# A change to a kernel

A Trainium2 kernel in raw Bass. Each change is traced through the code before it is run; then its result is given, and at the end why.

## The inputs

From the reference program:

~~~python
kernel_name = 'mk_adaln_attn_ffn_d1_seqx_r8_6647e6'
~~~

The reference program's inputs, by name, type and shape:

~~~text
x: float32 [4, 256, 128]
fside_Bx1x1024x16_0: float32 [4, 1, 128, 16]
cond_1024: float32 [4, 128]
L0_cond_W: float32 [128, 128]
L0_cond_fc_bias: float32 [128]
L0_attn_Wq: float32 [128, 1024]
L0_attn_Wkv: float32 [128, 2048]
L0_attn_Wo: float32 [1024, 128]
L0_attn_bo: float32 [128]
L0_attn_rel_emb: float32 [129, 64]
L0_cond2_W_z: float32 [128, 128]
L0_cond2_U_z: float32 [128, 128]
L0_cond2_C_z: float32 [128, 128]
L0_cond2_b_z: float32 [128]
L0_cond2_W_r: float32 [128, 128]
L0_cond2_U_r: float32 [128, 128]
L0_cond2_C_r: float32 [128, 128]
L0_cond2_b_r: float32 [128]
L0_cond2_W: float32 [128, 128]
L0_cond2_U: float32 [128, 128]
L0_cond2_C: float32 [128, 128]
L0_cond2_b: float32 [128]
L0_ffn_gate_w: float32 [8, 128]
L0_ffn_w_gate: float32 [8, 64, 128]
L0_ffn_w_up: float32 [8, 64, 128]
L0_ffn_w_down: float32 [8, 128, 64]
~~~

## The kernel

This version passes the check below.

~~~python
from contextlib import ExitStack
import concourse.bass as bass
from concourse import mybir
F32 = mybir.dt.float32
F16 = mybir.dt.float16
BF16 = mybir.dt.bfloat16
U32 = mybir.dt.uint32
ALU = mybir.AluOpType
ACT = mybir.ActivationFunctionType
B, T, D = 4, 256, 128
RANK = 16
HEADS, DH = 16, 64
PAIRS = HEADS // 2
INNER = HEADS * DH
POS = 64
RELS = 2 * POS + 1
SCALE = DH ** -0.5
EXPERTS, HID = 8, 64
LOWEST = 3.0e38
SPLIT = 4096.0
CT = 32
CHUNKS = T // CT
ROWS = CT * B
UNITS = CHUNKS * 4 * B
QUADS = UNITS // 4
EW = T + CT - 1
PITCH = EW + 1
E_RING, SKEW_RING, POS_RING, Q_RING, Z_RING = 3, 4, 12, 8, 3
LEAD = 22
PREP_LEAD = 32
PROJ_LAG = 17
WIDE = 60
FILLER = 512
TILES = B * T // 128
JOBS = (("q", 0, 0), ("q", 1, 1), ("rel", 0, 2), ("k", 0, 3), ("k", 1, 0), ("A", 0, 1), ("A", 1, 2), ("A", 2, 3), ("A", 3, 0),
        ("R", 0, 7), ("R", 1, 6), ("R", 2, 5), ("R", 3, 4), ("R", 4, 1), ("R", 5, 2),
        ("v", 0, 3), ("v", 1, 0), ("y", 0, 7), ("y", 1, 6), ("B", 0, 2), ("B", 1, 3), ("B", 2, 0), ("B", 3, 7))
def build(nc, x, side, cond, w_cond, fc_bias, wq, wkv, wo, bo, rel,
          w_z, u_z, c_z, b_z, w_r, u_r, c_r, b_r, w_c, u_c, c_c, b_c,
          gate_w, w_gate, w_up, w_down, out):
    with ExitStack() as ctx:
        def sb(name, shape, dt=F32):
            return ctx.enter_context(nc.sbuf_tensor(name, shape, dt))
        def sem(name):
            return ctx.enter_context(nc.semaphore(name))
        bank = [ctx.enter_context(nc.psum_tensor(f"bank{i}", [128, 512], F32)) for i in range(8)]
        skew = nc.dram_tensor("skew", (SKEW_RING, 128, 4, PITCH), F32, kind="Internal").ap()
        ident = sb("ident", [128, 128])
        flip = sb("flip", [128, 128])
        iota = sb("iota", [128, EXPERTS])
        zeros = sb("zeros", [128, 512], F16)
        x_nat = sb("x_nat", [128, B * T // 128, D])
        f_nat = sb("f_nat", [128, B, RANK])
        cond_nat = sb("cond_nat", [B, D])
        w_nat = sb("w_nat", [128, D])
        rel_nat = sb("rel_nat", [128, 2, DH])
        cols = sb("cols", [128, 5])
        wq_sb = sb("wq_sb", [128, INNER])
        wkv_sb = sb("wkv_sb", [128, 2 * INNER])
        wo_sb = sb("wo_sb", [128, PAIRS, D])
        wx = sb("wx", [128, 3, D])
        wu = sb("wu", [128, 3, D])
        wc = sb("wc", [128, 3, D])
        gate_nat = sb("gate_nat", [EXPERTS, D])
        ffn_nat = sb("ffn_nat", [128, 3, 512])
        xT = sb("xT", [128, B * T])
        wT = sb("wT", [128, D])
        condT = sb("condT", [128, B])
        ybias = sb("ybias", [128, B])
        fT = sb("fT", [RANK, B, 128])
        mix = sb("mix", [128, B, D])
        yT = sb("yT", [128, B * T])
        yc = sb("yc", [128, CHUNKS, B, CT])
        y_nat = sb("y_nat", [128, B * T // 128, D])
        relT = sb("relT", [128, RELS])
        wqT = sb("wqT", [128, PAIRS, D])
        wkT = sb("wkT", [128, PAIRS, D])
        wvT = sb("wvT", [128, PAIRS, D])
        qk = sb("qk", [128, HEADS, D])
        qr = sb("qr", [128, HEADS, RELS])
        vo = sb("vo", [128, HEADS, D])
        far = sb("far", [128, CHUNKS, HEADS])
        qp = sb("qp", [128, Q_RING, B, CT, 4])
        e_sb = sb("e_sb", [128, E_RING, 4, PITCH])
        pos = sb("pos", [128, POS_RING, T])
        s_sb = sb("s_sb", [128, 2, T])
        p_sb = sb("p_sb", [128, 2, T])
        pt_sb = sb("pt_sb", [128, 2, T])
        z_sb = sb("z_sb", [128, Z_RING, 4, B, CT])
        nmax = sb("nmax", [128, 8])
        rsum = sb("rsum", [128, 8])
        rinv = sb("rinv", [128, 8])
        x1T = sb("x1T", [128, T, B])
        vbias = sb("vbias", [128, 3, B])
        up32 = sb("up32", [128, D])
        parts = sb("parts", [128, 3, D], BF16)
        uw = sb("uw", [128, 3, D], BF16)
        u32 = sb("u32", [128, 2, D])
        uc = sb("uc", [128, D])
        trz = sb("trz", [128, 2, 2, B])
        st = {n: sb(n, [128, 2, WIDE if dt == F16 else B], dt) for n, dt in (
            ("hh", F32), ("q8", F32), ("b1", F16), ("b8", F32), ("b2", F16), ("z8", F32), ("g8", F32))}
        h0 = sb("h0", [128, 1, B])
        hist = sb("hist", [128, T, B])
        ffnT = sb("ffnT", [128, 3, 512])
        gateT = sb("gateT", [128, EXPERTS])
        lg = sb("lg", [128, EXPERTS])
        top = sb("top", [128, 8])
        idx = sb("idx", [128, 8], U32)
        idxf = sb("idxf", [128, 1])
        rw = sb("rw", [128, 1])
        rw2 = sb("rw2", [128, 1])
        act_pad = sb("act_pad", [128, 1])
        pad = sb("pad", [128, 4])
        mask = sb("mask", [128, EXPERTS])
        gm = sb("gm", [128, EXPERTS, HID])
        um = sb("um", [128, EXPERTS, HID])
        th = sb("th", [128, EXPERTS, HID])
        sg = sb("sg", [128, EXPERTS, HID])
        aT = sb("aT", [128, 4, 128])
        y_out = sb("y_out", [128, D])
        ld = {n: sem(f"ld_{n}") for n in ("x", "cond", "rel", "wq", "wkv", "wo", "gru", "ffn")}
        consts, zeros_ok = sem("consts"), sem("zeros_ok")
        setup_pe, setup_act, setup_dve = sem("setup_pe"), sem("setup_act"), sem("setup_dve")
        job_pe, job_act, job_dve = sem("job_pe"), sem("job_act"), sem("job_dve")
        yc_ok, far_done, far_ok = sem("yc_ok"), sem("far_done"), sem("far_ok")
        vb_done, vb_ok, u_self, u_ok = sem("vb_done"), sem("vb_ok"), sem("u_self"), sem("u_ok")
        pr_done, fill_ok = sem("pr_done"), sem("fill_ok")
        e_act, e_dve, q_act, q_dve = sem("e_act"), sem("e_dve"), sem("q_act"), sem("q_dve")
        e_stored = [sem(f"e_stored{i}") for i in range(SKEW_RING)]
        pos_in = [sem(f"pos_in{i}") for i in range(POS_RING)]
        s_done, s_ready, p_ready, rinv_ok, pn_ok = sem("s_done"), sem("s_ready"), sem("p_ready"), sem("rinv_ok"), sem("pn_ok")
        t_done, pt_ok, v_done, z_ok = sem("t_done"), sem("pt_ok"), sem("v_done"), sem("z_ok")
        pj_done, pj_all, x1_ready = sem("pj_done"), sem("pj_all"), sem("x1_ready")
        gru_init, bits_set, seed_ok = sem("gru_init"), sem("bits_set"), sem("seed_ok")
        r_pre, z_pre, c_pre = sem("r_pre"), sem("z_pre"), sem("c_pre")
        tr_ok, tz_ok, hh_ok = sem("tr_ok"), sem("tz_ok"), sem("hh_ok")
        q8_ok, z8_ok, b8_ok, b1_ok, b2_ok = sem("q8_ok"), sem("z8_ok"), sem("b8_ok"), sem("b1_ok"), sem("b2_ok")
        g8_ok, d8_ok = sem("g8_ok"), sem("d8_ok")
        w_done, w_ok = sem("w_done"), sem("w_ok")
        lg_done, g_done, u_done, at_done, y_done = sem("lg_done"), sem("g_done"), sem("u_done"), sem("at_done"), sem("y_done")
        lg_ok, top_ok, idx_ok, idxf_ok, rwt_ok, mask_ok = (sem(n) for n in ("lg_ok", "top_ok", "idx_ok", "idxf_ok", "rwt_ok", "mask_ok"))
        gm_ok, um_ok, th_ok, sg_ok, ah_ok, aT_ok, y_ok = (sem(n) for n in ("gm_ok", "um_ok", "th_ok", "sg_ok", "ah_ok", "aT_ok", "y_ok"))
        stored = sem("stored")
        block = ctx.enter_context(nc.Block())
        col = lambda v: v.rearrange("(p a) -> p a", a=1)
        yc2 = yc[:, :, :, :].rearrange("p c b t -> p c (b t)")
        qp2 = qp[:, :, :, :, :].rearrange("p q b t h -> p q b (t h)")
        qp3 = qp[:, :, :, :, :].rearrange("p q b t h -> p q (b t) h")
        z2 = z_sb[:, :, :, :, :].rearrange("p q h b t -> p q h (b t)")
        x1f = x1T[:, :, :].rearrange("p t b -> p (t b)")
        hf = hist[:, :, :].rearrange("p t b -> p (t b)")
        def job_heads(kind, a):
            if kind == "R":
                return [a % 2 + 2 * h for h in range(3 * (a // 2), min(PAIRS, 3 * (a // 2) + 3))]
            return [a % 2 + 2 * h for h in range(4 * (a // 2), 4 * (a // 2) + 4)]
        def job_move(copy, kind, a, src):
            if kind in ("q", "k", "v"):
                return copy({"q": wqT, "k": wkT, "v": wvT}[kind][:, 4 * a:4 * a + 4, :].rearrange("p u d -> p (u d)"), src[:, :])
            if kind == "rel":
                return copy(relT[:, 0:2 * POS], src[:, 0:2 * POS])
            if kind == "y":
                return copy(y_nat[:, 4 * a:4 * a + 4, :].rearrange("p u d -> p (u d)"), src[:, :])
            heads = job_heads(kind, a)
            n = RELS if kind == "R" else D
            return copy({"A": qk, "R": qr, "B": vo}[kind][:, heads[0]:heads[-1] + 1:2, :],
                        src[:, 0:n * len(heads)].rearrange("p (h d) -> p h d", d=n))
        def x_bank(duo):
            return bank[1] if duo < PREP_LEAD // 2 and duo % 2 else bank[4]
        def e_move(copy, duo):
            q, h, c0 = duo // 2, 2 * (duo % 2), duo // 8 * CT
            at, k0, k1 = max(0, c0 - CT), max(0, CT - c0), min(2 * POS, EW + CT - c0)
            return copy(e_sb[:, q % E_RING, h:h + 2, at:at + k1 - k0],
                        x_bank(duo)[:, 0:256].rearrange("p (h k) -> p h k", h=2)[:, :, k0:k1])
        def q_move(copy, duo):
            q, h = duo // 2, 2 * (duo % 2)
            return copy(qp3[:, q % Q_RING, :, h:h + 2], x_bank(duo)[:, 256:512].rearrange("p (h n) -> p n h", h=2))
        def by_act(duo):
            return duo // 2 + 1 if duo < PREP_LEAD // 2 else duo + 1 - PREP_LEAD // 4
        def by_dve(duo):
            return min((duo + 1) // 2, PREP_LEAD // 4)
        def s_bank(n):
            return bank[7] if n < LEAD and n % 2 else bank[2]
        def t_bank(n):
            return bank[0] if n < LEAD - 1 and n % 2 else bank[3]
        def z_part(n):
            return bank[6][:, 256:384] if n < LEAD - 2 else bank[3][:, 256:384]
        def pre(gate, c, k, n=B):
            at = (256 if gate == 2 else 0) + c % 2 * 128 + k * B
            return bank[0 if gate == 0 else 1][:, at:at + n]
        @block.sync
        def _(sp):
            sp.dma_start(x_nat[:, :, :], x.rearrange("b (a p) d -> p (b a) d", p=128)).then_inc(ld["x"], 16)
            sp.dma_start(f_nat[:, :, :], side.rearrange("b a p r -> p (b a) r")).then_inc(ld["cond"], 16)
            for e in range(2):
                sp.dma_start(rel_nat[:, e, :], rel[0:128, :]).then_inc(ld["rel"], 16)
                sp.dma_start(relT[e * DH:(e + 1) * DH, 2 * POS:RELS], rel[2 * POS:RELS, :].rearrange("a d -> d a")).then_inc(ld["rel"], 16)
            sp.wait_ge(ld["wkv"], 16)
            sp.dma_start(wo_sb[:, :, :], wo.rearrange("(u p) d -> p u d", p=128)).then_inc(ld["wo"], 16)
            sp.dma_start(cols[:, 1:2], col(bo)).then_inc(ld["gru"], 16)
            for k, (w_, u_, c_, b_) in enumerate(((w_r, u_r, c_r, b_r), (w_z, u_z, c_z, b_z), (w_c, u_c, c_c, b_c))):
                sp.dma_start(cols[:, k + 2:k + 3], col(b_)).then_inc(ld["gru"], 16)
                sp.dma_start(wc[:, k, :], c_).then_inc(ld["gru"], 16)
                sp.dma_start(wx[:, k, :], w_).then_inc(ld["gru"], 16)
                sp.dma_start(wu[:, k, :], u_).then_inc(ld["gru"], 16)
            def load_ffn():
                sp.dma_start(gate_nat[:, :], gate_w).then_inc(ld["ffn"], 16)
                for j, w_ in enumerate((w_gate, w_up)):
                    sp.dma_start(ffn_nat[:, j, :].rearrange("p (a d) -> p a d", a=4),
                                 w_.rearrange("e n d -> (e n) d").rearrange("(a p) d -> p a d", p=128)).then_inc(ld["ffn"], 16)
                sp.dma_start(ffn_nat[:, 2, :].rearrange("p (e n) -> p e n", e=EXPERTS),
                             w_down.rearrange("e d n -> d e n")).then_inc(ld["ffn"], 16)
            def skew_quad(q):
                sp.wait_ge(e_act, by_act(2 * q + 1))
                sp.wait_ge(e_dve, by_dve(2 * q + 1))
                sp.wait_ge(fill_ok, q + 1)
                for n in range(4 * (q - SKEW_RING), 4 * (q - SKEW_RING) + 4):
                    if n >= 0:
                        sp.wait_ge(pos_in[n % POS_RING], 16 * (n // POS_RING + 1))
                sp.dma_start(skew[q % SKEW_RING, :, :, 0:EW], e_sb[:, q % E_RING, :, 0:EW]).then_inc(e_stored[q % SKEW_RING], 16)
            def unskew_unit(n):
                q, b = n // 4, n % 4
                if b == 0:
                    sp.wait_ge(e_stored[q % SKEW_RING], 16 * (q // SKEW_RING + 1))
                if n >= POS_RING:
                    sp.wait_ge(s_ready, n - POS_RING + 1)
                src = skew[q % SKEW_RING]
                src = bass.AP(tensor=src.tensor, offset=src.offset + b * CT * 4 * PITCH + CT - 1,
                              ap=[[4 * PITCH - 1, CT], [PITCH, 4], [1, T]])
                sp.dma_start(pos[:, n % POS_RING, :], src).then_inc(pos_in[n % POS_RING], 16)
            def store(tau):
                sp.wait_ge(y_ok, tau + 1)
                sp.dma_start(out[:, tau * CT:(tau + 1) * CT, :].rearrange("b t d -> t b d"), y_out[:, :]).then_inc(stored, 16)
            for q in range(QUADS):
                skew_quad(q)
                for b in range(4):
                    unskew_unit(4 * q + b)
                if q == 4:
                    load_ffn()
                if q >= 15 and (q - 15) % 4 == 0:
                    store((q - 15) // 4)
            for tau in range(5, TILES):
                store(tau)
            sp.wait_ge(stored, 16 * TILES)
        @block.gpsimd
        def _(pool):
            pool.memset(ident[:, :], 0.0).then_inc(consts, 1)
            pool.memset(flip[:, :], 0.0).then_inc(consts, 1)
            pool.wait_ge(consts, 2)
            pool.affine_select(out=ident[:, :], in_=ident[:, :], compare_op=ALU.not_equal, fill=1.0,
                               base=0, pattern=[[-1, 128]], channel_multiplier=1).then_inc(consts, 1)
            pool.affine_select(out=flip[:, :], in_=flip[:, :], compare_op=ALU.not_equal, fill=1.0,
                               base=-127, pattern=[[1, 128]], channel_multiplier=1).then_inc(consts, 1)
            for e in range(EXPERTS):
                pool.memset(iota[:, e:e + 1], float(e))
            pool.memset(zeros[:, :], 0.0).then_inc(zeros_ok, 1)
            pool.wait_ge(setup_act, 6)
            for c in range(CHUNKS):
                pool.tensor_copy(yc[:, c, :, :], yT[:, :].rearrange("p (b t) -> p b t", b=B)[:, :, c * CT:(c + 1) * CT]).then_inc(yc_ok, 1)
            def fill(q):
                c0 = q // 4 * CT
                if q >= E_RING:
                    pool.wait_ge(e_stored[(q - E_RING) % SKEW_RING], 16 * ((q - E_RING) // SKEW_RING + 1))
                pool.wait_ge(e_act, by_act(2 * q + 1))
                pool.wait_ge(e_dve, by_dve(2 * q + 1))
                left, right = max(0, c0 - CT), max(0, T - 2 * CT - 1 - c0)
                ins = None
                if left:
                    pool.wait_ge(far_ok, 1)
                    ins = pool.tensor_copy(e_sb[:, q % E_RING, :, 0:left],
                                           far[:, q // 4, 4 * (q % 4):4 * (q % 4) + 4].unsqueeze(2).broadcast_to([128, 4, left]))
                if right:
                    ins = pool.tensor_copy(e_sb[:, q % E_RING, :, EW - right:EW],
                                           e_sb[:, q % E_RING, :, EW - right - 1:EW - right].broadcast_to([128, 4, right]))
                ins.then_inc(fill_ok, 1)
            def normalize(n):
                pool.wait_ge(rinv_ok, n + 1)
                pool.tensor_scalar(p_sb[:, n % 2, :], p_sb[:, n % 2, :], rinv[:, n % 8:n % 8 + 1], None, ALU.mult).then_inc(pn_ok, 1)
            for q in range(4):
                fill(q)
            pool.wait_ge(ld["gru"], 208)
            pool.tensor_copy(parts[:, 0, :], wu[:, 0, :]).then_inc(u_self, 1)
            pool.wait_ge(u_self, 1)
            pool.tensor_tensor(up32[:, :], wu[:, 0, :], parts[:, 0, :], ALU.subtract).then_inc(u_self, 1)
            pool.wait_ge(u_self, 2)
            pool.tensor_copy(parts[:, 1, :], up32[:, :]).then_inc(u_self, 1)
            pool.wait_ge(u_self, 3)
            pool.tensor_tensor(parts[:, 2, :], up32[:, :], parts[:, 1, :], ALU.subtract).then_inc(u_self, 1)
            for j in range(2):
                pool.tensor_scalar(u32[:, j, :], wu[:, j, :], 0.5 / SPLIT, None, ALU.mult).then_inc(u_ok, 1)
            pool.tensor_scalar(uc[:, :], wu[:, 2, :], 0.25 / SPLIT, None, ALU.mult).then_inc(u_ok, 1)
            pool.wait_ge(u_self, 4)
            pool.tensor_scalar(uw[:, :, :], parts[:, :, :], -0.25 / SPLIT, None, ALU.mult).then_inc(u_ok, 1)
            for n in range(LEAD):
                if n >= 1:
                    normalize(n - 1)
                if n < 16 and n % 4 == 3:
                    fill(4 + n // 4)
            def tile_stage(tau, k):
                if k == 18:
                    pool.wait_ge(th_ok, 2 * tau + 2)
                    pool.wait_ge(gm_ok, 2 * tau + 2)
                    pool.tensor_tensor(sg[:, :, :], th[:, :, :], gm[:, :, :], ALU.mult).then_inc(sg_ok, 1)
                    pool.wait_ge(sg_ok, 3 * tau + 1)
                    pool.tensor_tensor(sg[:, :, :], sg[:, :, :], gm[:, :, :], ALU.add).then_inc(sg_ok, 1)
                if k == 20:
                    pool.wait_ge(um_ok, 2 * tau + 2)
                    pool.wait_ge(sg_ok, 3 * tau + 2)
                    pool.wait_ge(at_done, 2 * tau)
                    pool.tensor_tensor(um[:, :, :], sg[:, :, :], um[:, :, :], ALU.mult).then_inc(ah_ok, 1)
                    pool.memset(pad[:, 3:4], 0.0).then_inc(sg_ok, 1)
            for s in range(T // 2):
                n = LEAD + s - 1
                if n < UNITS:
                    normalize(n)
                m = PREP_LEAD + s - 1
                if s and m < UNITS and m % 4 == 3:
                    fill(m // 4)
                if s >= CT // 2:
                    tile_stage(s // (CT // 2) - 1, 2 * s % CT)
            for k in range(CT):
                tile_stage(TILES - 1, k)
        @block.tensor
        def _(pe):
            def mm(o, w_, x_, start=True, stop=True):
                return pe.matmul(o, w_, x_, start=start, stop=stop, skip_group_check=True)
            def job(j):
                kind, a, at_bank = JOBS[j]
                o = bank[at_bank]
                for last in range(j):
                    if JOBS[last][2] == at_bank and last % 2 == 0:
                        pe.wait_ge(job_act, last // 2 + 1)
                    elif JOBS[last][2] == at_bank:
                        pe.wait_ge(job_dve, last // 2 + 1)
                if kind == "R" and at_bank >= 4:
                    pe.wait_ge(setup_act, 10 - at_bank)
                if kind in ("q", "k", "v"):
                    w_ = wq_sb if kind == "q" else wkv_sb
                    at = (4 * a + (PAIRS if kind == "v" else 0)) * 128
                    for i in range(4):
                        ins = pe.transpose(o[:, i * 128:(i + 1) * 128], w_[:, at + i * 128:at + (i + 1) * 128], ident[:, :])
                elif kind == "rel":
                    ins = pe.transpose(o[:, 0:128], rel_nat[:, :, :].rearrange("p a d -> p (a d)"), flip[:, :])
                elif kind == "y":
                    for i in range(4):
                        ins = pe.transpose(o[:, i * 128:(i + 1) * 128], yT[:, (4 * a + i) * 128:(4 * a + i + 1) * 128], ident[:, :])
                else:
                    for i, h in enumerate(job_heads(kind, a)):
                        half = slice(h % 2 * DH, h % 2 * DH + DH)
                        if kind == "A":
                            ins = mm(o[:, i * D:(i + 1) * D], wqT[half, h // 2, :], wkT[half, h // 2, :])
                        elif kind == "R":
                            ins = mm(o[:, i * RELS:(i + 1) * RELS], wqT[half, h // 2, :], relT[half, :])
                        else:
                            ins = mm(o[:, i * D:(i + 1) * D], wvT[half, h // 2, :], wo_sb[half, h // 2, :])
                ins.then_inc(job_pe, 1)
            pe.wait_ge(consts, 4)
            pe.wait_ge(ld["x"], 16)
            for s in range(2):
                for k in range(4):
                    ins = pe.transpose(bank[s][:, k * 128:(k + 1) * 128], x_nat[:, s * 4 + k, :], ident[:, :])
                ins.then_inc(setup_pe, 1)
            pe.wait_ge(ld["cond"], 64)
            pe.transpose(bank[2][:, 0:128], w_nat[:, :], ident[:, :])
            pe.transpose(bank[2][:, 128:128 + B], cond_nat[:, :], ident[0:B, 0:B]).then_inc(setup_pe, 1)
            for b in range(B):
                ins = pe.transpose(bank[3][0:RANK, b * 128:(b + 1) * 128], f_nat[:, b, :], ident[:, :])
            ins.then_inc(setup_pe, 1)
            pe.wait_ge(ld["wq"], 16)
            pe.wait_ge(setup_dve, 1)
            job(0)
            pe.wait_ge(setup_act, 2)
            for b in range(B):
                ins = mm(bank[5][:, b * 128:(b + 1) * 128], fT[:, b, :], fT[:, b, :])
            ins.then_inc(setup_pe, 1)
            pe.wait_ge(setup_dve, 2)
            job(1)
            pe.wait_ge(ld["rel"], 64)
            job(2)
            pe.wait_ge(setup_dve, 5)
            for b in range(B):
                mm(bank[7 - b][:, 0:T], mix[:, b, :], xT[:, b * T:(b + 1) * T]).then_inc(setup_pe, 1)
            pe.wait_ge(ld["wkv"], 16)
            job(3)
            job(4)
            pe.wait_ge(job_act, 3)
            pe.wait_ge(job_dve, 2)
            for j in range(5, 19):
                job(j)
            pe.wait_ge(job_act, 8)
            pe.wait_ge(job_dve, 7)
            def prep(m):
                c, h, duo, e = m // HEADS, m % HEADS, m // 2, m % 2
                if e == 0:
                    before = duo - 2 if duo <= PREP_LEAD // 2 else duo - 1
                    if before >= 0 and (before % 2 == 0 or before >= PREP_LEAD // 2):
                        pe.wait_ge(e_act, by_act(before))
                        pe.wait_ge(q_act, by_act(before))
                    elif before >= 0:
                        pe.wait_ge(e_dve, by_dve(before))
                        pe.wait_ge(q_dve, by_dve(before))
                    if h == 0:
                        pe.wait_ge(yc_ok, c + 1)
                o = x_bank(duo)
                mm(o[:, e * 128:(e + 1) * 128], yc2[:, c, :], qr[:, h, 0:2 * POS])
                ins = mm(o[:, 256 + e * 128:256 + (e + 1) * 128], qk[:, h, :], yc2[:, c, :])
                if e == 1:
                    ins.then_inc(pr_done, 1)
            def scores(n):
                q, b = n // 4, n % 4
                pe.wait_ge(q_act, by_act(2 * q + 1))
                pe.wait_ge(q_dve, by_dve(2 * q + 1))
                if n >= 2:
                    pe.wait_ge(s_ready, n - 1 if n <= LEAD else n)
                mm(s_bank(n)[:, 0:T], qp2[:, q % Q_RING, b, :], yT[:, b * T:(b + 1) * T]).then_inc(s_done, 1)
            def transposes(n):
                pe.wait_ge(pn_ok, n + 1)
                if n < LEAD - 1 and n >= 2:
                    pe.wait_ge(pt_ok, n - 1)
                if n >= LEAD - 1:
                    pe.wait_ge(z_ok, n)
                for r in range(2):
                    ins = pe.transpose(t_bank(n)[:, r * 128:(r + 1) * 128], p_sb[:, n % 2, r * 128:(r + 1) * 128], ident[:, :])
                ins.then_inc(t_done, 1)
            def values(n):
                b = n % 4
                pe.wait_ge(pt_ok, n + 1)
                if n >= 1:
                    pe.wait_ge(z_ok, n)
                for r in range(2):
                    ins = mm(z_part(n), y_nat[:, 2 * b + r, :], pt_sb[:, n % 2, r * 128:(r + 1) * 128], start=(r == 0), stop=(r == 1))
                ins.then_inc(v_done, 1)
            def project(m):
                q, h = m // 4, m % HEADS
                if m % 4 == 0:
                    pe.wait_ge(z_ok, m + 4)
                if h == 0 and m:
                    pe.wait_ge(x1_ready, m // HEADS)
                mm(bank[5][:, 0:128], vo[:, h, :], z2[:, q % Z_RING, m % 4, :], start=(h == 0), stop=(h == HEADS - 1)).then_inc(pj_done, 1)
            for m in range(4):
                prep(m)
            pe.wait_ge(ld["wo"], 16)
            pe.wait_ge(job_act, 9)
            pe.wait_ge(job_dve, 8)
            job(19)
            job(20)
            for m in range(4, 8):
                prep(m)
            job(21)
            job(22)
            for m in range(8, HEADS):
                prep(m)
            pe.wait_ge(yc_ok, CHUNKS)
            pe.wait_ge(job_act, 10)
            for c in range(CHUNKS):
                ins = mm(bank[6][:, c * HEADS:(c + 1) * HEADS], yc2[:, c, :], qr[:, :, 2 * POS])
            ins.then_inc(far_done, 1)
            pe.wait_ge(ld["gru"], 208)
            for k in range(3):
                ins = mm(bank[5][:, 4 * k:4 * k + 4], wc[:, k, :], condT[:, :])
            ins.then_inc(vb_done, 1)
            pe.wait_ge(job_act, 12)
            pe.wait_ge(job_dve, 11)
            pe.wait_ge(far_ok, 1)
            for n in range(LEAD):
                scores(n)
                if n < PREP_LEAD - HEADS:
                    prep(HEADS + n)
                if n >= 2:
                    values(n - 2)
                if n >= 1:
                    transposes(n - 1)
                if n == 6:
                    pe.wait_ge(vb_ok, 1)
                if n >= 6:
                    project(n - 6)
            def filler():
                mm(bank[4][:, 0:FILLER], uw[:, 0, :], zeros[:, 0:FILLER])
            def gate_input(c, gate):
                mm(pre(gate, c, 0, 128), wx[:, gate, :], x1f[:, c * 128:(c + 1) * 128], start=False)
            pe.wait_ge(zeros_ok, 1)
            pe.wait_ge(u_ok, 4)
            pe.wait_ge(pt_ok, LEAD - 2)
            pe.wait_ge(e_dve, PREP_LEAD // 4)
            pe.wait_ge(q_dve, PREP_LEAD // 4)
            for k in range(2):
                ins = mm(bank[k][:, :], uw[:, 0, :], zeros[:, :])
            ins.then_inc(bits_set, 1)
            pe.wait_ge(e_act, PREP_LEAD // 4)
            pe.wait_ge(q_act, PREP_LEAD // 4)
            for k in range(5):
                filler()
            pe.wait_ge(x1_ready, 1)
            pe.wait_ge(seed_ok, 1)
            pe.wait_ge(gru_init, 1)
            for gate in range(3):
                gate_input(0, gate)
            def weights(t):
                if t in (1, 3, 5, 7, 13, 15):
                    i = (1, 3, 5, 7, 13, 15).index(t)
                    j, half = i // 2, i % 2
                    if i == 0:
                        pe.wait_ge(ld["ffn"], 64)
                        pe.wait_ge(z_ok, LEAD - 2)
                        pe.wait_ge(s_ready, LEAD)
                    if i == 4:
                        pe.wait_ge(w_ok, 2)
                    for k in range(2 * half, 2 * half + 2):
                        ins = pe.transpose(bank[6 + j % 2][:, k * 128:(k + 1) * 128], ffn_nat[:, j, k * 128:(k + 1) * 128], ident[:, :])
                    ins.then_inc(w_done, 1)
                if t == 17:
                    pe.wait_ge(w_ok, 4)
                    pe.transpose(bank[7][:, 0:EXPERTS], gate_nat[:, :], ident[0:EXPERTS, 0:EXPERTS]).then_inc(w_done, 1)
            def tile_stage(tau, k):
                rows = slice(tau * 128, (tau + 1) * 128)
                if k == 0:
                    pe.wait_ge(w_ok, 7)
                    pe.wait_ge(d8_ok, (tau + 1) * CT + 1)
                    pe.wait_ge(y_ok, tau)
                    mm(bank[7][:, 0:EXPERTS], hf[:, rows], gateT[:, :]).then_inc(lg_done, 1)
                if 1 <= k < 5:
                    q = k - 1
                    if q == 0:
                        pe.wait_ge(aT_ok, 2 * tau)
                    ins = mm(bank[6][:, q * 128:(q + 1) * 128], hf[:, rows], ffnT[:, 0, q * 128:(q + 1) * 128])
                    if q == 3:
                        ins.then_inc(g_done, 1)
                if 5 <= k < 9:
                    q = k - 5
                    if q == 0:
                        pe.wait_ge(lg_ok, tau + 1)
                    ins = mm(bank[7][:, q * 128:(q + 1) * 128], hf[:, rows], ffnT[:, 1, q * 128:(q + 1) * 128])
                    if q == 3:
                        ins.then_inc(u_done, 1)
                if k in (21, 22):
                    half = k - 21
                    if half == 0:
                        pe.wait_ge(ah_ok, tau + 1)
                    for q in range(2 * half, 2 * half + 2):
                        ins = pe.transpose(bank[6][:, q * 128:(q + 1) * 128], um[:, 2 * q:2 * q + 2, :].rearrange("p e n -> p (e n)"), ident[:, :])
                    ins.then_inc(at_done, 1)
                if k == 23:
                    pe.wait_ge(um_ok, 2 * tau + 2)
                    mm(bank[7][:, 0:D], x1f[:, rows], ident[:, :], stop=False)
                if k in (24, 25, 27, 28):
                    q = (24, 25, 27, 28).index(k)
                    pe.wait_ge(aT_ok, 2 * tau + 1 + q // 2)
                    ins = mm(bank[7][:, 0:D], aT[:, q, :], ffnT[:, 2, q * 128:(q + 1) * 128], start=False, stop=(q == 3))
                    if q == 3:
                        ins.then_inc(y_done, 1)
            def between(t):
                s = (t - 1) // 2
                if t % 2 == 1 and LEAD + s < UNITS:
                    scores(LEAD + s)
                elif t and t % 2 == 0 and PREP_LEAD + s < UNITS:
                    prep(PREP_LEAD + s)
                elif t and (t % 2 == 0 or s >= UNITS - LEAD + 2):
                    if s == UNITS - PREP_LEAD:
                        pe.wait_ge(e_act, by_act(UNITS // 2 - 1))
                        pe.wait_ge(q_act, by_act(UNITS // 2 - 1))
                    filler()
            def beside(t):
                s = t // 2
                if t % 2 == 0 and LEAD + s - 2 < UNITS:
                    values(LEAD + s - 2)
                if t % 2 == 1:
                    if LEAD + s - 1 < UNITS:
                        transposes(LEAD + s - 1)
                    if s == 0:
                        project(PROJ_LAG - 1)
                    if PROJ_LAG + s < UNITS:
                        project(PROJ_LAG + s)
                if s >= UNITS - LEAD + 2:
                    filler()
                if t < CT:
                    weights(t)
                else:
                    tile_stage(t // CT - 1, t % CT)
            for t in range(T):
                c, k = divmod(t, CT)
                now, before = t % 2, 1 - t % 2
                d8 = hist[:, t - 1:t, :] if t else h0[:, :, :]
                pe.wait_ge(b1_ok, t + 1)
                for j in range(3):
                    mm(pre(0, c, k, WIDE), uw[:, j, :], st["b1"][:, before, :], start=False)
                pe.wait_ge(b2_ok, t + 1)
                for j in range(2):
                    mm(pre(0, c, k, WIDE), uw[:, j, :], st["b2"][:, before, :], start=False)
                if k == CT - 1 and c + 1 < CHUNKS:
                    pe.wait_ge(x1_ready, c + 2)
                    pe.wait_ge(seed_ok, c + 2)
                    gate_input(c + 1, 0)
                between(t)
                pe.wait_ge(g8_ok, t + 1)
                mm(pre(0, c, k), u32[:, 0, :], st["g8"][:, before, :], start=False).then_inc(r_pre, 1)
                if k == CT - 1 and c + 1 < CHUNKS:
                    gate_input(c + 1, 1)
                if k == 0 and c:
                    gate_input(c, 2)
                pe.wait_ge(d8_ok, t + 1)
                mm(pre(1, c, k), u32[:, 1, :], d8, start=False).then_inc(z_pre, 1)
                beside(t)
                pe.wait_ge(q8_ok, t + 1)
                pe.wait_ge(tz_ok, t + 1)
                mm(pre(2, c, k), uc[:, :], st["q8"][:, now, :], start=False).then_inc(c_pre, 1)
            for k in range(CT):
                tile_stage(TILES - 1, k)
        @block.scalar
        def _(act):
            act.dma_start(w_nat[:, :], w_cond).then_inc(ld["cond"], 16)
            act.dma_start(cond_nat[:, :], cond).then_inc(ld["cond"], 16)
            act.dma_start(cols[:, 0:1], col(fc_bias)).then_inc(ld["cond"], 16)
            act.dma_start(wq_sb[:, :], wq).then_inc(ld["wq"], 16)
            act.dma_start(wkv_sb[:, :], wkv).then_inc(ld["wkv"], 16)
            cp = lambda o, i: act.activation(o, i, ACT.Copy)
            def job(j):
                kind, a, at_bank = JOBS[j]
                act.wait_ge(job_pe, j + 1)
                job_move(cp, kind, a, bank[at_bank]).then_inc(job_act, 1)
            act.wait_ge(consts, 4)
            act.activation(act_pad[:, :], ident[:, 0:1], ACT.Gelu)
            act.wait_ge(setup_pe, 3)
            cp(wT[:, :], bank[2][:, 0:128]).then_inc(setup_act, 1)
            act.wait_ge(setup_pe, 4)
            cp(fT[:, :, :].rearrange("p b n -> p (b n)"), bank[3][0:RANK, :]).then_inc(setup_act, 1)
            job(0)
            job(2)
            act.wait_ge(setup_dve, 3)
            for b in range(B):
                act.wait_ge(setup_pe, 6 + b)
                act.activation(yT[:, b * T:(b + 1) * T], bank[7 - b][:, 0:T], ACT.Gelu,
                               bias=ybias[:, b:b + 1]).then_inc(setup_act, 1)
            for j in range(4, 20, 2):
                job(j)
            def move_e(duo):
                q = duo // 2
                act.wait_ge(pr_done, duo + 1)
                if q >= E_RING:
                    act.wait_ge(e_stored[(q - E_RING) % SKEW_RING], 16 * ((q - E_RING) // SKEW_RING + 1))
                e_move(cp, duo).then_inc(e_act, 1)
            def move_q(duo):
                q = duo // 2
                act.wait_ge(pr_done, duo + 1)
                if q >= Q_RING:
                    act.wait_ge(s_done, 4 * (q - Q_RING) + 4)
                q_move(cp, duo).then_inc(q_act, 1)
            def exps(n):
                act.wait_ge(s_ready, n + 1)
                if n >= 2:
                    act.wait_ge(t_done, n - 1)
                act.activation(p_sb[:, n % 2, :], s_sb[:, n % 2, :], ACT.Exp, bias=nmax[:, n % 8:n % 8 + 1], scale=-1.0,
                               accum_out=rsum[:, n % 8:n % 8 + 1]).then_inc(p_ready, 1)
            def move_pt(n):
                act.wait_ge(t_done, n + 1)
                act.wait_ge(v_done, n - 1)
                cp(pt_sb[:, n % 2, :], t_bank(n)[:, 0:T]).then_inc(pt_ok, 1)
            def move_z(n):
                q, b = n // 4, n % 4
                act.wait_ge(v_done, n + 1)
                if b == 0 and q >= Z_RING:
                    act.wait_ge(pj_done, 4 * (q - Z_RING) + 4)
                cp(z_sb[:, q % Z_RING, :, b, :], z_part(n).rearrange("p (t h) -> p h t", h=4)).then_inc(z_ok, 1)
            for duo in range(0, HEADS // 2, 2):
                move_e(duo)
                move_q(duo)
                if duo < 4:
                    job(20 + duo)
            act.wait_ge(far_done, 1)
            cp(far[:, :, :].rearrange("p c h -> p (c h)"), bank[6][:, 0:CHUNKS * HEADS]).then_inc(far_ok, 1)
            for n in range(LEAD):
                if n < PREP_LEAD - HEADS and n % 4 == 1:
                    move_e((HEADS + n) // 2)
                    move_q((HEADS + n) // 2)
                exps(n)
                if n >= 2:
                    move_z(n - 2)
            def tile_stage(tau, k):
                pre_ = lambda b_, half: bank[b_][:, half * 256:(half + 1) * 256]
                if k == 6:
                    act.wait_ge(top_ok, tau + 1)
                    act.activation(rw[:, :], top[:, 0:1], ACT.Tanh, scale=0.5).then_inc(rwt_ok, 1)
                if k in (14, 18):
                    half = (k - 14) // 4
                    act.wait_ge(gm_ok, 2 * tau + half + 1)
                    act.wait_ge(sg_ok, 3 * tau)
                    act.activation(th[:, 4 * half:4 * half + 4, :], gm[:, 4 * half:4 * half + 4, :], ACT.Tanh, scale=0.5).then_inc(th_ok, 1)
                if k in (22, 26):
                    half = (k - 22) // 4
                    act.wait_ge(at_done, 2 * tau + half + 1)
                    if half == 0:
                        act.wait_ge(y_done, tau)
                        act.wait_ge(at_done, 2 * tau + 2)
                    cp(aT[:, 2 * half:2 * half + 2, :].rearrange("p a n -> p (a n)"), pre_(6, half)).then_inc(aT_ok, 1)
            for t in range(T):
                (s, odd), (c, k) = divmod(t, 2), divmod(t, CT)
                if t and not odd and LEAD + s - 1 < UNITS:
                    exps(LEAD + s - 1)
                if odd:
                    if LEAD + s - 2 < UNITS:
                        move_z(LEAD + s - 2)
                    if s and s % 2 == 0 and PREP_LEAD + s - 1 < UNITS:
                        move_q((PREP_LEAD + s - 1) // 2)
                now = t % 2
                act.wait_ge(r_pre, t + 1)
                act.activation(trz[:, now, 0, :], pre(0, c, k), ACT.Tanh, scale=0.5).then_inc(tr_ok, 1)
                act.wait_ge(z_pre, t + 1)
                act.activation(trz[:, now, 1, :], pre(1, c, k), ACT.Tanh, scale=0.5).then_inc(tz_ok, 1)
                if odd and LEAD + s - 1 < UNITS:
                    move_pt(LEAD + s - 1)
                if not odd and s and s % 2 == 0 and PREP_LEAD + s - 1 < UNITS:
                    move_e((PREP_LEAD + s - 1) // 2)
                if c:
                    tile_stage(c - 1, k)
                act.wait_ge(c_pre, t + 1)
                act.activation(st["hh"][:, now, :], pre(2, c, k), ACT.Tanh).then_inc(hh_ok, 1)
            for k in range(CT):
                tile_stage(TILES - 1, k)
        @block.vector
        def _(dve):
            cp = dve.tensor_copy
            stt = dve.scalar_tensor_tensor
            def job(j):
                kind, a, at_bank = JOBS[j]
                dve.wait_ge(job_pe, j + 1)
                job_move(cp, kind, a, bank[at_bank]).then_inc(job_dve, 1)
            dve.wait_ge(setup_pe, 1)
            cp(xT[:, 0:512], bank[0][:, :]).then_inc(setup_dve, 1)
            dve.wait_ge(setup_pe, 3)
            cp(xT[:, 512:1024], bank[1][:, :])
            dve.wait_ge(setup_act, 1)
            cp(condT[:, :], bank[2][:, 128:128 + B]).then_inc(setup_dve, 1)
            dve.wait_ge(setup_dve, 2)
            dve.tensor_scalar(ybias[:, :], condT[:, :], cols[:, 0:1], None, ALU.add).then_inc(setup_dve, 1)
            dve.wait_ge(setup_pe, 5)
            for b in range(B):
                ins = stt(mix[:, b, :], bank[5][:, b * 128:(b + 1) * 128], 1.0 / (D * RANK), wT[:, :], ALU.mult, ALU.add)
            ins.then_inc(setup_dve, 2)
            job(1)
            for n, ok in (("b1", b1_ok), ("b2", b2_ok), ("g8", g8_ok)):
                dve.memset(st[n][:, :, :], 0.0).then_inc(ok, 1)
            dve.memset(h0[:, :, :], 0.0).then_inc(d8_ok, 1)
            dve.memset(pad[:, :], 0.0).then_inc(gru_init, 1)
            for j in range(3, 18, 2):
                job(j)
            def move_eq(duo):
                q = duo // 2
                dve.wait_ge(pr_done, duo + 1)
                if q >= E_RING:
                    dve.wait_ge(e_stored[(q - E_RING) % SKEW_RING], 16 * ((q - E_RING) // SKEW_RING + 1))
                e_move(cp, duo).then_inc(e_dve, 1)
                q_move(cp, duo).then_inc(q_dve, 1)
            def sums(n):
                dve.wait_ge(s_done, n + 1)
                dve.wait_ge(pos_in[n % POS_RING], 16 * (n // POS_RING + 1))
                if n >= 2:
                    dve.wait_ge(p_ready, n - 1)
                dve.memset(pad[:, n % 2:n % 2 + 1], 0.0)
                dve.tensor_tensor_reduce(out=s_sb[:, n % 2, :], in0=s_bank(n)[:, 0:T], in1=pos[:, n % POS_RING, :], scale=-SCALE,
                                         scalar=LOWEST, op0=ALU.add, op1=ALU.min, accum_out=nmax[:, n % 8:n % 8 + 1]).then_inc(s_ready, 1)
            def invert(n):
                dve.wait_ge(p_ready, n + 1)
                dve.reciprocal(rinv[:, n % 8:n % 8 + 1], rsum[:, n % 8:n % 8 + 1]).then_inc(rinv_ok, 1)
            def move_pt(n):
                dve.wait_ge(t_done, n + 1)
                if n >= 2:
                    dve.wait_ge(v_done, n - 1)
                cp(pt_sb[:, n % 2, :], t_bank(n)[:, 0:T]).then_inc(pt_ok, 1)
            def residual(c):
                dve.wait_ge(pj_done, (c + 1) * HEADS)
                dve.wait_ge(ld["gru"], 208)
                stt(x1T[:, c * CT:(c + 1) * CT, :].rearrange("p t b -> p b t"), bank[5][:, 0:128].rearrange("p (b t) -> p b t", b=B),
                    cols[:, 1:2], xT[:, :].rearrange("p (b t) -> p b t", b=B)[:, :, c * CT:(c + 1) * CT],
                    ALU.add, ALU.add).then_inc(x1_ready, 1)
            def seed_r(c):
                return cp(pre(0, c, 0, 128).rearrange("p (t b) -> p t b", b=B), vbias[:, 0:1, :].broadcast_to([128, CT, B]))
            def seed_zc(c):
                cp(pre(1, c, 0, 128).rearrange("p (t b) -> p t b", b=B), vbias[:, 1:2, :].broadcast_to([128, CT, B]))
                return cp(pre(2, c, 0, 128).rearrange("p (t b) -> p t b", b=B), vbias[:, 2:3, :].broadcast_to([128, CT, B]))
            for duo in range(1, HEADS // 2, 2):
                move_eq(duo)
                if duo < 4:
                    job(18 + duo)
            dve.wait_ge(vb_done, 1)
            dve.wait_ge(ld["gru"], 208)
            for k in range(3):
                ins = dve.tensor_scalar(vbias[:, k, :], bank[5][:, 4 * k:4 * k + 4], cols[:, 2 + k:3 + k], None, ALU.add)
            ins.then_inc(vb_ok, 1)
            for n in range(LEAD):
                if n >= 1:
                    invert(n - 1)
                if n >= 2:
                    move_pt(n - 2)
                sums(n)
                if n < PREP_LEAD - HEADS and n % 4 == 3:
                    move_eq((HEADS + n) // 2)
            dve.wait_ge(bits_set, 1)
            dve.wait_ge(vb_ok, 1)
            seed_r(0)
            seed_zc(0).then_inc(seed_ok, 1)
            residual(0)
            move_pt(LEAD - 2)
            def weights(t):
                if t in (4, 6, 8, 10, 16, 18):
                    i = (4, 6, 8, 10, 16, 18).index(t)
                    j, half = i // 2, i % 2
                    part = slice(half * 256, half * 256 + 256)
                    dve.wait_ge(w_done, i + 1 + (1 - half))
                    dve.tensor_scalar(ffnT[:, j, part], bank[6 + j % 2][:, part], 0.5 if j == 2 else 0.5 / SPLIT, None, ALU.mult).then_inc(w_ok, 1)
                if t == 20:
                    dve.wait_ge(w_done, 7)
                    dve.tensor_scalar(gateT[:, :], bank[7][:, 0:EXPERTS], 0.5 / SPLIT, None, ALU.mult).then_inc(w_ok, 1)
            def tile_stage(tau, k):
                def gated(o, b_, half, ok):
                    part = slice(4 * half, 4 * half + 4)
                    src = bank[b_][:, :].rearrange("p (e n) -> p e n", e=EXPERTS)
                    dve.tensor_tensor(o[:, part, :], src[:, part, :], mask[:, part].unsqueeze(2).broadcast_to([128, 4, HID]),
                                      ALU.mult).then_inc(ok, 1)
                if k == 2:
                    dve.wait_ge(lg_done, tau + 1)
                    cp(lg[:, :], bank[7][:, 0:EXPERTS]).then_inc(lg_ok, 1)
                if k == 4:
                    dve.wait_ge(lg_ok, tau + 1)
                    dve.memset(pad[:, 2:3], 0.0)
                    dve.max(top[:, :], lg[:, :]).then_inc(top_ok, 1)
                if k == 6:
                    dve.wait_ge(top_ok, tau + 1)
                    dve.memset(pad[:, 2:3], 0.0)
                    dve.max_index(idx[:, :], top[:, :], lg[:, :]).then_inc(idx_ok, 1)
                if k == 8:
                    dve.wait_ge(idx_ok, tau + 1)
                    cp(idxf[:, :], idx[:, 0:1])
                    dve.wait_ge(rwt_ok, tau + 1)
                    dve.tensor_scalar(rw2[:, :], rw[:, :], 0.5, 0.5, ALU.mult, ALU.add).then_inc(idxf_ok, 1)
                    dve.wait_ge(idxf_ok, tau + 1)
                    dve.tensor_scalar(mask[:, :], iota[:, :], idxf[:, :], rw2[:, :], ALU.is_equal, ALU.mult).then_inc(mask_ok, 1)
                if k in (10, 12):
                    dve.wait_ge(mask_ok, tau + 1)
                    dve.wait_ge(g_done, tau + 1)
                    dve.wait_ge(sg_ok, 3 * tau)
                    gated(gm, 6, (k - 10) // 2, gm_ok)
                if k in (14, 16):
                    dve.wait_ge(u_done, tau + 1)
                    dve.wait_ge(at_done, 2 * tau)
                    gated(um, 7, (k - 14) // 2, um_ok)
                if k == 30:
                    dve.wait_ge(y_done, tau + 1)
                    if tau:
                        dve.wait_ge(stored, 16 * tau)
                    cp(y_out[:, :], bank[7][:, 0:D]).then_inc(y_ok, 1)
            dve.wait_ge(gru_init, 1)
            for t in range(T):
                (s, odd), (c, k) = divmod(t, 2), divmod(t, CT)
                now = t % 2
                if odd:
                    if LEAD + s < UNITS:
                        sums(LEAD + s)
                else:
                    if k == CT - 2 and c + 1 < CHUNKS:
                        residual(c + 1)
                    if c:
                        tile_stage(c - 1, k)
                    else:
                        weights(t)
                d8 = hist[:, t - 1:t, :].rearrange("p a b -> p (a b)") if t else h0[:, 0, :]
                new = {n: a[:, now, 0:B] for n, a in st.items()}
                tr, tz = trz[:, now, 0, :], trz[:, now, 1, :]
                dve.wait_ge(tr_ok, t + 1)
                dve.wait_ge(d8_ok, t + 1)
                stt(new["q8"], tr, 1.0, d8, ALU.add, ALU.mult).then_inc(q8_ok, 1)
                seeds = k == CT - 4 and c + 1 < CHUNKS
                if seeds:
                    seed_r(c + 1)
                dve.wait_ge(tz_ok, t + 1)
                dve.tensor_scalar(new["z8"], tz, 1.0, SPLIT, ALU.add, ALU.mult).then_inc(z8_ok, 1)
                stt(new["b8"], tz, -1.0, d8, ALU.add, ALU.mult).then_inc(b8_ok, 1)
                stt(new["b1"], tz, -1.0, d8, ALU.add, ALU.mult).then_inc(b1_ok, 1)
                dve.wait_ge(b8_ok, t + 1)
                dve.wait_ge(b1_ok, t + 2)
                dve.tensor_tensor(new["b2"], new["b8"], new["b1"], ALU.subtract).then_inc(b2_ok, 1)
                if not odd and LEAD + s - 1 < UNITS:
                    invert(LEAD + s - 1)
                dve.wait_ge(hh_ok, t + 1)
                dve.wait_ge(z8_ok, t + 1)
                dve.tensor_tensor(new["g8"], new["z8"], new["hh"], ALU.mult).then_inc(g8_ok, 1)
                if seeds:
                    seed_zc(c + 1).then_inc(seed_ok, 1)
                dve.wait_ge(g8_ok, t + 2)
                stt(hist[:, t:t + 1, :].rearrange("p a b -> p (a b)"), new["b8"], -0.5, new["g8"], ALU.mult, ALU.add).then_inc(d8_ok, 1)
            for k in range(CT):
                tile_stage(TILES - 1, k)
_INS = ['x', 'fside_Bx1x1024x16_0', 'cond_1024', 'L0_cond_W', 'L0_cond_fc_bias', 'L0_attn_Wq', 'L0_attn_Wkv', 'L0_attn_Wo',
        'L0_attn_bo', 'L0_attn_rel_emb', 'L0_cond2_W_z', 'L0_cond2_U_z', 'L0_cond2_C_z', 'L0_cond2_b_z', 'L0_cond2_W_r',
        'L0_cond2_U_r', 'L0_cond2_C_r', 'L0_cond2_b_r', 'L0_cond2_W', 'L0_cond2_U', 'L0_cond2_C', 'L0_cond2_b',
        'L0_ffn_gate_w', 'L0_ffn_w_gate', 'L0_ffn_w_up', 'L0_ffn_w_down']
def kernel(**inputs):
    import numpy as _np
    import concourse.bacc as _bacc
    from concourse import mybir as _mybir
    from concourse.bass_utils import run_bass_kernel_spmd as _run
    nc = _bacc.Bacc("TRN2", target_bir_lowering=False, num_devices=1)
    arrays, args = {}, []
    for name in _INS:
        a = _np.ascontiguousarray(inputs[name])
        arrays[f"in_{name}"] = a
        args.append(nc.dram_tensor(f"in_{name}", a.shape, _mybir.dt.from_np(a.dtype), kind="ExternalInput").ap())
    out = nc.dram_tensor("out", (B, T, D), _mybir.dt.float32, kind="ExternalOutput").ap()
    build(nc, *args, out)
    r = _run(nc, [arrays], core_ids=[0])
    return r.results[0]["out"]
~~~

## The check

Each version is built for the chip and then run in the instruction-level simulator with its race detector on. The run must end, and the outputs must be finite and agree with the reference within bounds. A version can fail by a data race, a semaphore race, a deadlock, NaN or inf, wrong values, a read of memory that it has not written, or a refusal by the build. The simulator fills memory that was never written with NaN and refuses most reads of bytes that still belong to an earlier tile. The race detector takes semaphore waits and drains, with what follows from them, as order. Queue order serves between TensorE's matmuls and transposes, except in the row-tile case below; on another engine it does not order a compute instruction's write after an earlier compute instruction's read, whatever the distance. It also counts as data races, when nothing orders them, two engines on one PSUM bank and 32-partition quadrant, reads included; two matmuls from different row tiles of one tiling mode into one bank and quadrant; and two Pool instructions in which different Q7 cores both read or both write the same 16 partitions, the cores being counted from each operand's start partition. A wait on an engine's compute instruction covers its earlier compute instructions. Most reads of SBUF or PSUM bytes last written under another tensor's name are refused, padding included.

## Change 1, to the kernel above

~~~diff
--- before.py
+++ after.py
@@ -35,6 +35,7 @@
 JOBS = (("q", 0, 0), ("q", 1, 1), ("rel", 0, 2), ("k", 0, 3), ("k", 1, 0), ("A", 0, 1), ("A", 1, 2), ("A", 2, 3), ("A", 3, 0),
         ("R", 0, 7), ("R", 1, 6), ("R", 2, 5), ("R", 3, 4), ("R", 4, 1), ("R", 5, 2),
         ("v", 0, 3), ("v", 1, 0), ("y", 0, 7), ("y", 1, 6), ("B", 0, 2), ("B", 1, 3), ("B", 2, 0), ("B", 3, 7))
+TILE_AT = (0, 1, 2, 3, 4, 5, 6, 7, 8, 21, 22, 23, 24, 25, 27, 28)
 def build(nc, x, side, cond, w_cond, fc_bias, wq, wkv, wo, bo, rel,
           w_z, u_z, c_z, b_z, w_r, u_r, c_r, b_r, w_c, u_c, c_c, b_c,
           gate_w, w_gate, w_up, w_down, out):
@@ -552,30 +553,41 @@
                 s = (t - 1) // 2
                 if t % 2 == 1 and LEAD + s < UNITS:
                     scores(LEAD + s)
-                elif t and t % 2 == 0 and PREP_LEAD + s < UNITS:
+                elif t % 2 == 1:
+                    filler()
+                elif t and PREP_LEAD + s < UNITS:
                     prep(PREP_LEAD + s)
-                elif t and (t % 2 == 0 or s >= UNITS - LEAD + 2):
+                elif t:
                     if s == UNITS - PREP_LEAD:
                         pe.wait_ge(e_act, by_act(UNITS // 2 - 1))
                         pe.wait_ge(q_act, by_act(UNITS // 2 - 1))
                     filler()
+                    if LEAD + s - 2 < UNITS:
+                        filler()
             def beside(t):
-                s = t // 2
-                if t % 2 == 0 and LEAD + s - 2 < UNITS:
-                    values(LEAD + s - 2)
-                if t % 2 == 1:
+                s, k = t // 2, t % CT
+                spare = 0 if t < CT or k in TILE_AT else 1
+                if t % 2 == 0:
+                    if LEAD + s - 2 < UNITS:
+                        values(LEAD + s - 2)
+                    else:
+                        spare += 1
+                else:
                     if LEAD + s - 1 < UNITS:
                         transposes(LEAD + s - 1)
                     if s == 0:
                         project(PROJ_LAG - 1)
                     if PROJ_LAG + s < UNITS:
                         project(PROJ_LAG + s)
-                if s >= UNITS - LEAD + 2:
-                    filler()
+                    else:
+                        spare += 1
                 if t < CT:
                     weights(t)
                 else:
-                    tile_stage(t // CT - 1, t % CT)
+                    tile_stage(t // CT - 1, k)
+                if PROJ_LAG + s >= UNITS - 4:
+                    for _ in range(spare):
+                        filler()
             for t in range(T):
                 c, k = divmod(t, CT)
                 now, before = t % 2, 1 - t % 2
~~~

### Trace

1. The hunks, in order.
- Hunk 1 adds the Python tuple `TILE_AT`, 16 values of `k`. It touches no buffer and no semaphore.
- Hunk 2a, in `between`: odd steps without `scores` now always call `filler()`. Even steps past the last `prep` take a branch `elif t:` with the guard, one `filler()`, and a second one while `LEAD + s - 2 < UNITS`.
- Hunk 2b, in `beside`: a counter `spare` replaces `if s >= UNITS - LEAD + 2: filler()`. The fillers are issued after `weights` or `tile_stage`, under `PROJ_LAG + s >= UNITS - 4`.
- The only device access that changes in number or place is `mm(bank[4][:, 0:FILLER], uw[:, 0, :], zeros[:, 0:FILLER])`: it writes bank 4 in all four quadrants and reads `uw` and `zeros`.

2. Constants. `CHUNKS` = 8, `UNITS` = 8·4·4 = 128, `LEAD` = 22, `PREP_LEAD` = 32, `PROJ_LAG` = 17, `T` = 256, `CT` = 32. In `between`, s = (t-1)//2; in `beside`, s = t//2. The two differ by one on even t.

3. Does the rewritten `between` still issue every `scores` and `prep`?
- t = 0: s = -1, t % 2 is 0, both odd tests fail, and `elif t` is false twice. Nothing is issued, as before.
- t = 1: s = 0, `scores(22)`. t = 2: s = 0, `prep(32)`, since the second odd test fails.
- t = 100: s = 49, `prep(81)`. t = 101: s = 50, `scores(72)`.
- t = 192: s = 95, `prep(127)`, the last. t = 211: s = 105, `scores(127)`, the last.
- t = 213: s = 106, 22 + 106 = 128, so a filler. Formerly odd fillers began at s = 108, t = 217; steps 213 and 215 are new.
The sequence of `scores` and `prep` is unchanged.

4. Who else uses bank 4 when a filler lands there? `x_bank(duo)` gives bank 4 for every duo from 16 on, so `prep` writes it and ScalarE reads it through `e_move` and `q_move`. The Trainium skill's PSUM page says two engines on one bank and quadrant at once is an error, and it must be guarded by semaphore. So the question is whether any filler can precede the last ScalarE move out of bank 4.
 - The guard is `if s == UNITS - PREP_LEAD`, s = 96, met on even t at t = 194. Its body waits `e_act` and `q_act` for `by_act(63)` = 63 + 1 - 8 = 56.
 - The moves: ScalarE does even duos below 16 (8 of them) and duos 16 to 63 (48), 56 in all. The wait therefore needs the last move of each kind.
 - t = 194 is still even and nonzero, with 32 + 96 = 128 not below `UNITS`, so it reaches `elif t:` and executes both waits before its first filler. The guard has survived the restructuring.

5. Is each filler in the main loop issued after t = 194's guard?
 - Even `between` fillers: t = 194 and later, with the waits ahead of them.
 - Odd `between` fillers: first at t = 213.
 - The second even filler needs 22 + s - 2 < 128, s < 108: t = 194 to 216. All follow the guard.
 - `beside` fillers need 17 + s >= 124, s >= 107, hence t >= 214.
 No `prep` comes after t = 192, so no ScalarE read of bank 4 exists beyond the 56 moves of each kind that the guard waits for. The five fillers before the loop are untouched and keep their own waits on 8 moves of each kind, which cover duos 0 to 14, while DVE's moves are covered by the `e_dve` and `q_dve` waits. Duos 16 to 23 are in bank 4 too: can they be unread there? `prep(HEADS + n)` runs for n up to 15, duos 8 to 15; duo 16 first comes at t = 2. That closes the early place as well.

6. The `spare` counter by hand.
 - t = 2: gate 17 + 1 >= 124 fails, no filler, and `spare` is 0.
 - t = 214: s = 107, k = 22, in `TILE_AT`, spare 0. 22 + 107 - 2 = 127, so `values(127)` runs. No filler.
 - t = 215: k = 23, spare 0; `transposes` needs 22 + 106 = 128 < 128 and at s = 107 is false; `project(124)` runs.
 - t = 216: s = 108, k = 24; no `values`, spare 1, one filler after `tile_stage`.
 - t = 221: s = 110, k = 29, spare 1; `project(127)` runs, one filler.
 - t = 223: s = 111, k = 31, spare 1 + 1 = 2.
 - t = 255: s = 127, k = 31, spare 2.
 `values` reaches 127, and `project` runs 16 at s = 0, then 17 to 127. `transposes` reaches 127 at s = 106, t = 213. None has lost a call or its waits.

7. Could moving fillers behind `tile_stage` upset an accumulation group? `filler` uses `start=True`, and the PSUM page says this clears bits in its own bank only. Open groups in the late loop sit in banks 0 and 1 (gates), 5 (projection) and 7 (`stop=False` from k = 23). Bank 4 carries none after t = 192. A filler between k = 23 and k = 28 in bank 7's chain leaves that chain alone.

8. Operands. `uw[:, 0, :]` is bf16 [128, 128], `zeros` fp16 [128, 512], the output 512 fp32 columns, one bank. The passing program already issues this form. `pe.wait_ge(u_ok, 4)` and `pe.wait_ge(zeros_ok, 1)` precede every filler, so both operands are written under their own names. No later line writes either.

9. Deadlock or semaphore trouble? A filler has no `then_inc` and no wait; the guard's waits are met by ScalarE at t = 192 (`move_e(63)`) and t = 193 (`move_q(63)`). Those need `pr_done` 64, incremented at PE's t = 192, and step 192's own chain, which PE issues before 194. No cycle arises. The `spare` waits removed: none, since the old filler block held no wait.

10. Do names clash? `k` in `beside` is local and equals `t % CT`, as `tile_stage` was given before; `_` in the range loop is local to `beside`. `t // CT - 1` is unchanged.

11. Weighing. Only the number and place of dummy matmuls change. The riskiest new access is the filler on bank 4 against ScalarE's last `e_move` and `q_move`; the lines `pe.wait_ge(e_act, by_act(UNITS // 2 - 1))` and its `q_act` twin at t = 194 precede all of them. No fault was found; a pass is the forecast.

Verdict before the run: it passes the check (chance of passing: 96 in 100).

### Result

The version passed the check. It also gave the right result on a Trainium2 chip.

## Why change 1 passed

A near version failed with a data race:

~~~text
PsumBankConflict: PSUM bank conflict (core 0): PE WRITE(bank4) and the earlier Activation READ(bank4) both use PSUM bank 4, partitions 0-31, and nothing orders them: the earlier instruction is Activation instruction #107 and engine PE is only synchronized with Activation instructions through #106.
Prior Instruction I-7777 : ACT Activation wait:S[s_done]>=4 out=[dt.float32@qp_set:[[4096, 128], [4, 128], [1, 2]]] in=[dt.float32@bank4_set+256:[[512, 128], [1, 128], [128, 2]], 0, 1, 0] func=ActivationFunctionType.Copy  update:S[q_act]++1
[cut]
~~~

From that version to this one:

~~~diff
--- before.py
+++ after.py
@@ -589,6 +589,4 @@
                     for _ in range(spare):
                         filler()
-                elif t % 2 == 1:
-                    mm(bank[4][:, 0:FILLER // 2], uw[:, 0, :], zeros[:, 0:FILLER // 2])
             for t in range(T):
                 c, k = divmod(t, CT)
~~~

The change alters only the number and place of dummy matmuls that write bank 4, a bank ScalarE reads through `e_move` and `q_move` for every duo from 16 on. It could most easily have broken if a filler were issued before the last such read.

The waits on `e_act` and `q_act` for `by_act(UNITS // 2 - 1)` = 56, under `if s == UNITS - PREP_LEAD`, are reached at t = 194, before that step's first filler. No `prep` follows t = 192. Every other loop filler comes later; `if PROJ_LAG + s >= UNITS - 4` lets none through in `beside` before t = 214, and with `spare` 0 at t = 214 and 215 the first one there comes at t = 216.

The near version shows what that gate and those waits prevent. Its `elif t % 2 == 1` arm writes bank 4 on odd steps before t = 214, with no wait. The message names a PE write against ScalarE's read of `bank4_set+256` with `wait:S[s_done]>=4`. In `move_q` that value means q = 8, so duo 16 or 17; likely `move_q(16)`, which ScalarE issues at t = 5 ahead of that step's Tanh. PE was synchronized only through instruction #106, and the read is #107.

The rule is in the message, the check and the PSUM skill page: two engines on one bank and quadrant need an order, even at disjoint columns (0 to 255 written, 256 to 511 read).

The trace in hindsight. The forecast was right. Steps 4 and 5 decided it: the 56-move wait at t = 194 precedes every loop filler in bank 4, and the near version's message confirms that bank as the danger. Recounted: 63 + 1 - 8 = 56; the last `prep` at t = 192; the first odd filler at t = 213; the first `beside` step past the gate at t = 214. The pass settles step 9's deadlock question and step 7's doubt about accumulation groups for the simulator; the separate chip run also gave the right result. No step rested on left-out lines.

To carry over. When dummy matmuls are moved or added, find every other engine that reads or writes their PSUM bank and quadrants, and check that each new issue point comes after a wait that covers every such access not itself ordered after the dummy matmul, even where the columns are disjoint.
